# A change to a kernel

A Trainium2 kernel in Tile for eight cores. Each change is traced through the code before it is run; then its result is given, and at the end why.

## The inputs

From the reference program:

~~~python
kernel_name = 'mk_decoder_preln_d1_seqx_r4_c11409'
~~~

The reference program's inputs, by name, type and shape, before any split over the cores:

~~~text
x: bfloat16 [8, 256, 256]
ctx_768: bfloat16 [8, 256, 192]
L0_attn_W_qkvb: bfloat16 [256, 3088]
L0_attn_W_o: bfloat16 [1024, 256]
L0_attn_ln_g: bfloat16 [256]
L0_attn_ln_b: bfloat16 [256]
L0_xattn_Wq: bfloat16 [256, 1024]
L0_xattn_Wk: bfloat16 [192, 1024]
L0_xattn_Wv: bfloat16 [192, 1024]
L0_xattn_Wout: bfloat16 [1024, 256]
L0_xattn_bout: bfloat16 [256]
L0_ffn_router_w: bfloat16 [256, 8]
L0_ffn_w1: bfloat16 [8, 256, 1024]
L0_ffn_w2: bfloat16 [8, 1024, 256]
~~~

## The kernel

This version passes the check below.

~~~python
import numpy as np
from concourse import mybir
import concourse.bass as bass
BF = mybir.dt.bfloat16
F32 = mybir.dt.float32
U32 = mybir.dt.uint32
AF = mybir.ActivationFunctionType
OP = mybir.AluOpType
AX = mybir.AxisListType
MESH = ("core_a", "core_b", "hbm")
GROUPS = [list(range(8))]
def input_shard_spec():
    return {
        "L0_xattn_Wq": (None, MESH),
        "L0_xattn_Wk": (None, MESH),
        "L0_xattn_Wv": (None, MESH),
        "L0_ffn_w1": (MESH, None, None),
        "L0_ffn_w2": (MESH, None, None),
    }
def _consts():
    import ml_dtypes
    p = np.arange(128)
    t, b = p // 16, p % 16
    same_b = b[:, None] == b[None, :]
    strict = same_b & (t[:, None] < t[None, :])
    incl = same_b & (t[:, None] <= t[None, :])
    same_t = t[:, None] == t[None, :]
    l1 = same_t & (b[:, None] < b[None, :])
    u = t[:, None] < t[None, :]
    blk = np.zeros((128, 2))
    blk[:64, 0] = 1
    blk[64:, 1] = 1
    iota = np.broadcast_to(np.arange(1, 257), (128, 256))
    cb = np.concatenate([np.eye(128), -1.0 * strict, incl, blk, l1, u, same_t, np.ones((128, 128)), iota], axis=1)
    cf = np.concatenate([
        np.eye(128), np.ones((128, 128)),
        np.broadcast_to(np.arange(8), (128, 8)),
        1 + p[:, None] + 128 * np.arange(16)[None, :],
        np.broadcast_to(256.0 * np.arange(8) + 1, (128, 8)),
    ], axis=1)
    spread = np.zeros((8, 4, 2, 64))
    for h in range(8):
        spread[h, h // 2, h % 2] = 1
    own = np.zeros((8, 128, 256), np.float32)
    for c in range(8):
        m = np.zeros((2, 8, 8))
        m[:, :, c] = 1
        own[c, :, :128] = m.reshape(1, 128)
        m = np.zeros((2, 8, 8))
        m[:, c, :] = 1
        own[c, :, 128:] = m.reshape(1, 128)
    return (cb.astype(ml_dtypes.bfloat16), cf.astype(np.float32), own, spread.reshape(8, 512).astype(ml_dtypes.bfloat16))
def kernel(tc, ins, outs):
    nc = tc.nc
    out = outs[0]
    EPS = 1e-5
    GAP_LN = 9
    LAG = 2
    SM = 1.5 / float(np.sqrt(128.0))
    KN2 = (60.0 / (16.0 * SM)) ** 2
    cb_np, cf_np, own_np, cs_np = _consts()
    cb_d = nc.inline_tensor(cb_np)
    cf_d = nc.inline_tensor(cf_np)
    own_d = nc.inline_tensor(own_np)
    cs_d = nc.inline_tensor(cs_np)
    pid_a = nc.sync.partition_id()
    import contextlib
    import itertools
    with contextlib.ExitStack() as es:
        P = lambda name, bufs=1: es.enter_context(tc.sbuf_pool(name=name, bufs=bufs))
        wp = P("weights")
        st = P("state")
        tmp = P("tmp", 2)
        tmp3 = P("tmp3", 4)
        tmp1 = P("tmp1", 1)
        psS = es.enter_context(tc.psum_pool(name="psS", bufs=3))
        psO = es.enter_context(tc.psum_pool(name="psO", bufs=3))
        psM = es.enter_context(tc.psum_pool(name="psM", bufs=2))
        cur = {"p": "s"}
        def M(name, dt=F32, n=512, tag=None):
            tag = tag or cur["p"]
            pool = {"s": psS, "o": psO, "m": psM}[tag]
            return pool.tile([128, n], dt, name=name, tag=tag)
        zero = wp.tile([128, 512], BF, name="zero")
        nc.vector.memset(zero[:], 0.0)
        ones1 = wp.tile([1, 512], BF, name="ones1")
        nc.vector.memset(ones1[:], 1.0)
        neg1 = wp.tile([128, 1], F32, name="neg1")
        nc.vector.memset(neg1[:], -1.0)
        xt = [st.tile([128, 256], BF, name=f"xt{g}") for g in range(2)]
        def load_x(g):
            src = ins["x"][:, 128 * g:128 * g + 128, :].rearrange("t (b r) d -> t b r d", r=8)
            nc.sync.dma_start(out=xt[g][:], in_=src[:, :, bass.ds(pid_a, 1), :].rearrange("t b o d -> t (b o) d"))
        load_x(0)
        idt = wp.tile([128, 128], BF, name="idt")
        nc.scalar.dma_start(out=idt[:], in_=cb_d[:, 0:128])
        wqkv = [wp.tile([128, 2, 1544], BF, name=f"wqkv{hf}") for hf in range(2)]
        wsrc = ins["L0_attn_W_qkvb"].rearrange("(k p) n -> p k n", p=128)
        cm = wp.tile([128, 258], BF, name="cm")
        ctx = wp.tile([128, 16, 192], BF, name="ctx")
        csrc = ins["ctx_768"].rearrange("b s c -> (b s) c").rearrange("(p j) c -> p j c", j=16)
        for hf in range(2):
            for k in range(2):
                nc.sync.dma_start(out=wqkv[hf][:, k, :], in_=wsrc[:, k, 1544 * hf:1544 * hf + 1544])
            if hf == 0:
                nc.sync.dma_start(out=cm[:], in_=cb_d[:, 128:386])
        nc.sync.dma_start(out=ctx[:], in_=csrc)
        load_x(1)
        cb = wp.tile([128, 768], BF, name="cb")
        nc.sync.dma_start(out=cb[:], in_=cb_d[:, 386:1154])
        cf = wp.tile([128, 288], F32, name="cf")
        nc.sync.dma_start(out=cf[:], in_=cf_d[:, :])
        spread = wp.tile([8, 512], BF, name="spread")
        nc.sync.dma_start(out=spread[:], in_=cs_d[:, :])
        vecs = wp.tile([128, 3, 256], BF, name="vecs")
        for i, nme in enumerate(("L0_attn_ln_g", "L0_attn_ln_b", "L0_xattn_bout")):
            nc.sync.dma_start(out=vecs[:, i], in_=ins[nme].rearrange("(o n) -> o n", o=1).to_broadcast([128, 256]))
        wkv = wp.tile([96, 2, 2, 128], BF, name="wkv")
        for i, nme in enumerate(("L0_xattn_Wk", "L0_xattn_Wv")):
            nc.sync.dma_start(out=wkv[:, :, i], in_=ins[nme].rearrange("(k p) n -> p k n", p=96))
        wo = wp.tile([128, 8, 256], BF, name="wo")
        nc.sync.dma_start(out=wo[:], in_=ins["L0_attn_W_o"].rearrange("(k p) n -> p k n", p=128))
        wq = wp.tile([128, 2, 128], BF, name="wq")
        nc.sync.dma_start(out=wq[:], in_=ins["L0_xattn_Wq"].rearrange("(k p) n -> p k n", p=128))
        wout = wp.tile([128, 8, 256], BF, name="wout")
        nc.sync.dma_start(out=wout[:], in_=ins["L0_xattn_Wout"].rearrange("(k p) n -> p k n", p=128))
        rw = wp.tile([128, 2, 8], BF, name="rw")
        nc.sync.dma_start(out=rw[:], in_=ins["L0_ffn_router_w"].rearrange("(k p) n -> p k n", p=128))
        w1 = wp.tile([128, 2, 1024], BF, name="w1")
        nc.sync.dma_start(out=w1[:], in_=ins["L0_ffn_w1"][0].rearrange("(k p) n -> p k n", p=128))
        w2 = wp.tile([128, 8, 256], BF, name="w2")
        nc.sync.dma_start(out=w2[:], in_=ins["L0_ffn_w2"][0].rearrange("(k p) n -> p k n", p=128))
        own = wp.tile([128, 256], F32, name="own")
        nc.sync.dma_start(out=own[:], in_=own_d[bass.ds(pid_a, 1)].rearrange("o p n -> (o p) n"))
        rwc = wp.tile([128, 2, 8], F32, name="rwc")
        ident = idt[:]
        maskT = cm[:, 0:256]
        blk2 = cm[:, 256:258]
        L1m, Um, STm = cb[:, 0:128], cb[:, 128:256], cb[:, 256:384]
        ones_b = cb[:, 384:512]
        iota = cb[:, 512:768]
        identf = cf[:, 0:128]
        ones_f = cf[:, 128:256]
        iota8 = cf[:, 256:264]
        slotid = cf[:, 264:280]
        mh = wp.tile([128, 1], F32, name="mh")
        nc.gpsimd.memset(mh[:], -0.5)
        mhalf = mh[:]
        def center_router():
            pc = M("prw", tag="o")
            for k in range(2):
                nc.tensor.matmul(pc[:, 0:8], lhsT=ones_b, rhs=rw[:, k, :], start=(k == 0), stop=(k == 1))
            mn = wp.tile([128, 8], F32, name="rwmean")
            nc.vector.tensor_scalar(mn[:], pc[:, 0:8], 1.0 / 256, None, OP.mult)
            nc.vector.tensor_tensor(rwc[:], rw[:], mn[:].unsqueeze(1).to_broadcast([128, 2, 8]), OP.subtract)
        def rstd_of(src, nm):
            s6 = tmp.tile([128, 6], F32, name=f"s6{nm}", tag=f"s6{nm[-1]}")
            nc.vector.bn_stats(s6[:], src)
            mv = tmp.tile([128, 2], F32, name=f"mv{nm}", tag=f"mv{nm[-1]}")
            nc.vector.bn_aggr(mv[:], s6[:])
            ve = tmp.tile([128, 1], F32, name=f"ve{nm}", tag=f"ve{nm[-1]}")
            nc.vector.tensor_scalar(ve[:], mv[:, 1:2], EPS, None, OP.add)
            rs = tmp.tile([128, 1], F32, name=f"rs{nm}", tag=f"rs{nm[-1]}")
            nc.gpsimd.tensor_tensor(rs[:], ve[:], mhalf, OP.pow)
            return mv[:, 0:1], rs[:]
        h32 = [st.tile([128, 256], F32, name=f"h32{g}") for g in range(2)]
        hT = [st.tile([128, 2, 128], BF, name=f"hT{g}") for g in range(2)]
        phi = [[st.tile([128, 8, 128], BF, name=f"phi{g}{hf}") for hf in range(2)] for g in range(2)]
        Y = [[st.tile([128, 512], BF, name=f"Y{g}{hf}") for hf in range(2)] for g in range(2)]
        AT = [st.tile([128, 16, 256], BF, name=f"AT{g}", tag=f"AT{g}") for g in range(2)]
        gam = [[st.tile([128, 8], F32, name=f"gam{g}{hf}") for hf in range(2)] for g in range(2)]
        rmB = [[st.tile([128, 512], BF, name=f"rmB{g}{hf}") for hf in range(2)] for g in range(2)]
        x1 = [st.tile([128, 256], F32, name=f"x1{g}") for g in range(2)]
        x1nT = [st.tile([128, 2, 128], BF, name=f"x1nT{g}") for g in range(2)]
        xall = [st.tile([128, 8, 2, 128], BF, name=f"xall{g}") for g in range(2)]
        w4 = [wqkv[hf][:].rearrange("p k (h c) -> p k h c", c=193) for hf in range(2)]
        wqk = [wp.tile([128, 2, 2, 512], BF, name=f"wqk{hf}") for hf in range(2)]
        def run(gen):
            for _ in gen:
                pass
        def wqk_copy(hf, k, kq, eng):
            off = 64 - 64 * kq
            eng(wqk[hf][:, k, kq, :].rearrange("p (h c) -> p h c", c=64), w4[hf][:, k, :, off:off + 64])
        def transpose_to(dst, src_bf, nm):
            pt = M(f"pt{nm}", BF, 1024)
            for k in range(2):
                nc.tensor.transpose(pt[:, 128 * k:128 * k + 128], src_bf[:, 128 * k:128 * k + 128], ident)
            return nc.vector.tensor_copy(dst[:].rearrange("p k n -> p (k n)"), pt[:, :256])
        def fw_ln(g):
            s6 = tmp.tile([128, 6], F32, name=f"s6a{g}", tag=f"s6{g}")
            nc.vector.bn_stats(s6[:], xt[g][:])
            yield
            mv = tmp.tile([128, 2], F32, name=f"mva{g}", tag=f"mv{g}")
            nc.vector.bn_aggr(mv[:], s6[:])
            yield
            ve = tmp.tile([128, 1], F32, name=f"vea{g}", tag=f"ve{g}")
            nc.vector.tensor_scalar(ve[:], mv[:, 1:2], EPS, None, OP.add)
            rs = tmp.tile([128, 1], F32, name=f"rsa{g}", tag=f"rs{g}")
            nc.gpsimd.tensor_tensor(rs[:], ve[:], mhalf, OP.pow)
            yield
            hb = tmp1.tile([128, 256], BF, name=f"hb{g}", tag=f"hb{g}")
            nc.vector.tensor_scalar(hb[:], xt[g][:], mv[:, 0:1], rs[:], OP.subtract, OP.mult)
            nc.gpsimd.tensor_scalar(h32[g][:], xt[g][:], mv[:, 0:1], rs[:], OP.subtract, OP.mult)
            yield
            transpose_to(hT[g], hb, f"h{g}")
        def fw_front(g, hf, kqs=(0, 1)):
            for kq in kqs:
                pk = M(f"pk{g}{hf}{kq}")
                nc.tensor.matmul(pk[:], lhsT=ones1[:, 0:128], rhs=ones1[:], start=True, stop=True, skip_group_check=True)
                if g == 0:
                    yield
                for jj in range(4):
                    for k in range(2):
                        nc.tensor.matmul(pk[:, 128 * jj:128 * jj + 128], lhsT=wqk[hf][:, k, kq, 128 * jj:128 * jj + 128], rhs=hT[g][:, k, :], start=False, stop=True, skip_group_check=True)
                e1 = tmp.tile([128, 512], F32, name=f"e1{g}{hf}{kq}", tag=f"e1{g}")
                nc.scalar.activation(e1[:], pk[:], AF.Exp, bias=neg1[:])
                nc.vector.scalar_tensor_tensor(phi[g][hf][:, 4 * kq:4 * kq + 4, :].rearrange("p b n -> p (b n)"), e1[:], 1.0, pk[:], OP.min, OP.max)
                yield
        def fw_beta(g, hf):
            sb = M(f"sb{g}{hf}")
            for k in range(2):
                nc.tensor.matmul(sb[:, 0:8], lhsT=hT[g][:, k, :], rhs=w4[hf][:, k, :, 192], start=(k == 0), stop=(k == 1))
            be = tmp.tile([128, 8], F32, name=f"be{g}{hf}", tag=f"be{g}")
            nc.scalar.activation(be[:], sb[:, 0:8], AF.Tanh, scale=0.5)
            yield
            sm = M(f"sm{g}{hf}")
            for j in range(8):
                nc.tensor.matmul(sm[:, 2 * j:2 + 2 * j], lhsT=phi[g][hf][:, j, :], rhs=blk2, start=True, stop=True)
            nk = tmp.tile([128, 16], F32, name=f"nk{g}{hf}", tag=f"nk{g}")
            nc.vector.tensor_copy(nk[:], sm[:, 0:16])
            rr = rrs[g, hf] = tmp.tile([128, 16], F32, name=f"rr{g}{hf}", tag=f"rr{g}")
            nc.vector.reciprocal(rr[:], nk[:])
            nc.vector.scalar_tensor_tensor(be[:], be[:], 1.0, rr[:, 0:8], OP.add, OP.mult)
            nc.vector.scalar_tensor_tensor(gam[g][hf][:], be[:], 0.5, rr[:, 0:8], OP.mult, OP.mult)
            nks[g, hf] = nk
        def fw_v(g, hf):
            pv = M(f"pv{g}{hf}")
            for k in range(2):
                nc.tensor.matmul(pv[:], lhsT=hT[g][:, k, :], rhs=w4[hf][:, k, :, 128:192], start=(k == 0), stop=(k == 1))
            yield
            nc.vector.tensor_tensor(Y[g][hf][:].rearrange("p (h d) -> p h d", d=64), pv[:].rearrange("p (h d) -> p h d", d=64),
                                    nks[g, hf][:, 0:8].unsqueeze(2).to_broadcast([128, 8, 64]), OP.mult)
        nks = {}
        apool = {}
        rrs = {}
        def fw_gram(g, hf):
            for jj in range(2):
                yield
                pg = [M(f"pg{g}{hf}{jj}{r}", tag=("m" if g else None)) for r in range(2)]
                for q in range(2):
                    j = 2 * jj + q
                    for r in range(2):
                        ph = phi[g][hf][64 * r:64 * r + 64]
                        nc.tensor.matmul(pg[r][:, 256 * q:256 * q + 256].rearrange("p (a n) -> p a n", a=2), lhsT=ph[:, j, :],
                                         rhs=ph.rearrange("p (a j) n -> p a j n", a=2)[:, :, j, :], start=True, stop=True)
                for r in range(2):
                    for q in range(2):
                        hh = 2 * (2 * jj + q) + r
                        h = 8 * hf + hh
                        if r == 1 and hf + jj + q < 3:
                            raw = tmp.tile([128, 256], BF, name=f"raw{g}{h}", tag=f"raw{g}")
                            nc.scalar.activation(raw[:], pg[r][:, 256 * q:256 * q + 256], AF.Copy, scale=gam[g][hf][:, hh:hh + 1])
                            apool[g] = (nc.vector if g else nc.gpsimd).tensor_tensor(AT[g][:, h, :], raw[:], maskT, OP.mult)
                        else:
                            nc.vector.scalar_tensor_tensor(AT[g][:, h, :], pg[r][:, 256 * q:256 * q + 256], gam[g][hf][:, hh:hh + 1], maskT, OP.mult, OP.mult)
        def fw_scale(g, hf, rr):
            run(fw_scale2(g, hf, rr))
        def fw_scale2(g, hf, rr):
            pr = M(f"pr{g}{hf}")
            nc.tensor.transpose(pr[:8, 0:128], rr[:, 8:16], identf)
            rT = tmp1.tile([8, 128], BF, name=f"rT{g}{hf}", tag=f"rT{g}")
            nc.vector.tensor_scalar(rT[:], pr[:8, 0:128], 0.125, None, OP.mult)
            yield
            yield
            pb = M(f"pb{g}{hf}")
            for j in range(4):
                nc.tensor.matmul(pb[:, 128 * j:128 * j + 128], lhsT=spread[:, 128 * j:128 * j + 128], rhs=rT[:], start=True, stop=True)
            nc.scalar.copy(rmB[g][hf][:], pb[:])
        def fw_iter(g, f, it, nch):
            w = 1024 // nch
            fn = [tmp.tile([128, w], BF, name=f"f{g}{it}{c}", tag=f"f{g}{c}") for c in range(nch)]
            pfs = []
            for c in range(nch):
                pf = M(f"pf{g}{it}{c}", tag="so"[c % 2])
                pfs.append(pf)
                yv = Y[g][c * w // 512][:, (c * w) % 512:(c * w) % 512 + w]
                onact = c % 2
                if onact:
                    nc.tensor.matmul(pf[:, :w], lhsT=ident, rhs=yv, start=True, stop=True, skip_group_check=True)
                for hh in range(w // 64):
                    h = c * (w // 64) + hh
                    mm = nc.tensor.matmul(pf[:, 64 * hh:64 * hh + 64], lhsT=AT[g][:, h, 0:128], rhs=f[c][:, 64 * hh:64 * hh + 64],
                                     start=not onact, stop=True, skip_group_check=True)
                if onact:
                    nc.scalar.copy(fn[c][:], pf[:, :w])
                else:
                    nc.vector.tensor_tensor(fn[c][:], yv, pf[:, :w], OP.add)
            return fn, mm
        def fw_back(g, f, nch):
            w = 1024 // nch
            oT = tmp1.tile([128, 8, 128], BF, name=f"oT{g}", tag=f"oT{g}")
            for c in range(2):
                yield
                po = M(f"po{g}{c}")
                for jj in range(4):
                    for r in range(2):
                        h = 2 * (4 * c + jj) + r
                        o0 = 64 * h % w
                        nc.tensor.matmul(po[64 * r:64 * r + 64, 128 * jj:128 * jj + 128], lhsT=f[64 * h // w][:, o0:o0 + 64], rhs=AT[g][:, h, 128:256], start=True, stop=True, skip_group_check=True)
                nc.vector.tensor_tensor(oT[:, 4 * c:4 * c + 4].rearrange("p a b -> p (a b)"), po[:], rmB[g][c][:], OP.mult)
            for _ in range(2):
                yield
            pa = M(f"pa{g}")
            for j in range(8):
                nc.tensor.matmul(pa[:, :256], lhsT=oT[:, j, :], rhs=wo[:, j, :], start=(j == 0), stop=(j == 7))
            y = tmp1.tile([128, 256], F32, name=f"y{g}", tag=f"y{g}")
            nc.vector.tensor_tensor(y[:], h32[g][:], pa[:, :256], OP.add)
            mu, rs = rstd_of(y[:], f"b{g}")
            u = tmp1.tile([128, 256], F32, name=f"u{g}", tag=f"u{g}")
            nc.vector.scalar_tensor_tensor(u[:], y[:], mu, vecs[:, 0], OP.subtract, OP.mult)
            xb = tmp1.tile([128, 256], F32, name=f"xb{g}", tag=f"xb{g}")
            with tc.issue_after(apool[0].ins):
                nc.gpsimd.tensor_tensor(xb[:], xt[g][:], vecs[:, 1], OP.add)
            nc.vector.scalar_tensor_tensor(x1[g][:], u[:], rs, xb[:], OP.mult, OP.add)
            mu, rs = rstd_of(x1[g][:], f"c{g}")
            xn = tmp1.tile([128, 256], BF, name=f"xn{g}", tag=f"xn{g}")
            nc.vector.tensor_scalar(xn[:], x1[g][:], mu, rs, OP.subtract, OP.mult)
            for _ in range(GAP_LN):
                yield
            transpose_to(x1nT[g], xn, f"x{g}")
            with tc.collective(replica_groups=GROUPS, shared_outs=[xall[g][:]], sems=1) as cc:
                n = cc.remote_dma_broadcast_einops(xall[g][:], x1nT[g][:], remote_sem=cc.sems[0], repeat="R p k n -> S p R k n")
                cc.wait_inc(cc.sems[0], n, acquire=[xall[g][:]])
        ctxT = [st.tile([128, 2048], BF, name=f"ctxT{k}", tag=f"ctxT{k}") for k in range(2)]
        KT = st.tile([128, 2048], BF, name="KT")
        V = st.tile([128, 16, 129], BF, name="V")
        nc.gpsimd.memset(V[:, :, 128:129], 1.0)
        def ctx_t():
            for jj in range(4):
                for k in range(2):
                    pt = M(f"pc{jj}{k}", BF, 1024, tag="m")
                    for q in range(4):
                        nc.tensor.transpose(pt[:96, 128 * q:128 * q + 128], ctx[:, 4 * jj + q, 96 * k:96 * k + 96], ident)
                    nc.scalar.copy(ctxT[k][:96, 512 * jj:512 * jj + 512], pt[:96, :512])
                    yield
        def kproj():
            for c in range(4):
                pk = M(f"pkk{c}", tag="m")
                for k in range(2):
                    nc.tensor.matmul(pk[:], lhsT=wkv[:, k, 0], rhs=ctxT[k][:96, 512 * c:512 * c + 512], start=(k == 0), stop=(k == 1))
                nc.scalar.copy(KT[:, 512 * c:512 * c + 512], pk[:])
                yield
        def vproj():
            for c in range(4):
                pk = M(f"pvv{c}", tag="o")
                for q in range(4):
                    j = 4 * c + q
                    for k in range(2):
                        nc.tensor.matmul(pk[:, 128 * q:128 * q + 128], lhsT=ctxT[k][:96, 128 * j:128 * j + 128], rhs=wkv[:, k, 1], start=(k == 0), stop=(k == 1))
                nc.scalar.copy(V[:, 4 * c:4 * c + 4, 0:128], pk[:].rearrange("p (a b) -> p a b", a=4))
                yield
        sno = [st.tile([128, 16], BF, name=f"sno{g}") for g in range(2)]
        reo = [st.tile([128, 8, 16], BF, name=f"reo{g}") for g in range(2)]
        for g in range(2):
            nc.gpsimd.memset(sno[g][:], 0.0)
        def guard():
            pm = M("pgm", tag="m")
            for k in range(2):
                nc.tensor.matmul(pm[:, :128], lhsT=wq[:, k, :], rhs=wq[:, k, :], start=(k == 0), stop=(k == 1))
            gm = tmp1.tile([128, 128], BF, name="gm", tag="gm")
            nc.scalar.copy(gm[:], pm[:, :128])
            kks = []
            for c in range(4):
                yield
                pk = M(f"pgk{c}", tag="m")
                nc.tensor.matmul(pk[:], lhsT=gm[:], rhs=KT[:, 512 * c:512 * c + 512], start=True, stop=True)
                kk = tmp1.tile([128, 512], BF, name=f"kk{c}", tag=f"kk{c}")
                nc.vector.tensor_tensor(kk[:], pk[:], KT[:, 512 * c:512 * c + 512], OP.mult)
                kks.append(kk)
            yield
            pn = M("pgn", tag="m")
            for c in range(4):
                for q in range(4):
                    nc.tensor.matmul(pn[:, 4 * c + q:4 * c + q + 1], lhsT=kks[c][:, 128 * q:128 * q + 128], rhs=ones_b[:, 0:1], start=True, stop=True, skip_group_check=True)
            km = tmp1.tile([128, 1], F32, name="km", tag="km")
            nc.vector.reduce_max(km[:], pn[:, 0:16], axis=AX.X)
            fl = tmp1.tile([128, 1], BF, name="fl", tag="fl")
            nc.vector.tensor_scalar(fl[:], km[:], KN2, None, OP.is_ge)
            yield
            pz = M("pgz", tag="m")
            nc.tensor.matmul(pz[:, 0:1], lhsT=ones_b, rhs=fl[:], start=True, stop=True)
            for g in range(2):
                nc.vector.tensor_scalar(sno[g][:, 8:9], pz[:, 0:1], 0.5, None, OP.is_ge)
        aT = [st.tile([128, 8, 128], BF, name=f"aT{g}") for g in range(2)]
        aR = [st.tile([128, 8, 128], BF, name=f"aR{g}") for g in range(2)]
        def qproj(g):
            qT = tmp1.tile([128, 2, 512], BF, name=f"qT{g}", tag=f"qT{g}")
            for c in range(2):
                pq = M(f"pq{g}{c}")
                for k in range(2):
                    nc.tensor.matmul(pq[:].rearrange("p (r n) -> p r n", r=4), lhsT=wq[:, k, :], rhs=xall[g][:, 4 * c:4 * c + 4, k, :], start=(k == 0), stop=(k == 1))
                nc.scalar.copy(qT[:, c], pq[:])
            return qT
        lastpr = [None]
        def attn(g, qT):
            po = [M(f"po{g}{b}", tag="o") for b in range(3)]
            for b in range(3):
                nc.tensor.matmul(po[b][:, 0:387], lhsT=zero[:, 0:128], rhs=zero[:, 0:387], start=True, stop=True, skip_group_check=True)
            prs = {}
            def scores(n):
                j, c = n // 2, n % 2
                pS = M(f"pS{g}{j}{c}", tag="s")
                nc.tensor.matmul(pS[:], lhsT=KT[:, 128 * j:128 * j + 128], rhs=qT[:, c, :], start=True, stop=True)
                prs[n] = lastpr[0] = tmp3.tile([128, 512], BF, name=f"pr{g}{j}{c}", tag="pr")
                nc.scalar.activation(prs[n][:], pS[:], AF.Exp, scale=SM)
            for n in range(LAG):
                scores(n)
            for n in range(32):
                if n + LAG < 32:
                    scores(n + LAG)
                j, c = n // 2, n % 2
                for rr in range(4):
                    r = 4 * c + rr
                    nc.tensor.matmul(po[r // 3][:, 129 * (r % 3):129 * (r % 3) + 129], lhsT=prs[n][:, 128 * rr:128 * rr + 128], rhs=V[:, j, :], start=False, stop=True, skip_group_check=True)
                yield
            rl = tmp.tile([128, 8], F32, name=f"rl{g}", tag=f"rl{g}")
            for b in range(3):
                nr = 3 if b < 2 else 2
                pv = po[b][:, 0:129 * nr].rearrange("p (r n) -> p r n", n=129)
                nc.vector.reciprocal(rl[:, 3 * b:3 * b + nr], pv[:, :, 128])
                if b == 2:
                    for r in range(6, 8):
                        nc.scalar.activation(aT[g][:, r, :], pv[:, r - 6, 0:128], AF.Copy, scale=rl[:, r:r + 1])
                    continue
                nc.vector.tensor_tensor(aT[g][:, 3 * b:3 * b + nr, :], pv[:, :, 0:128], rl[:, 3 * b:3 * b + nr].unsqueeze(2).to_broadcast([128, nr, 128]), OP.mult)
            exchange(g)
        def exchange(g):
            with tc.collective(replica_groups=GROUPS, shared_outs=[aR[g][:]], sems=1) as cc:
                n = cc.remote_dma_broadcast_einops(aR[g][:], aT[g][:], remote_sem=cc.sems[0], rearrange="R p S n -> S p R n")
                cc.wait_inc(cc.sems[0], n, acquire=[aR[g][:]])
        def attn_max(g):
            cur["p"] = "s"
            qT = tmp1.tile([128, 2, 512], BF, name=f"qT{g}", tag=f"qT{g}")
            for c in range(2):
                pq = M(f"fq{g}{c}")
                for k in range(2):
                    nc.tensor.matmul(pq[:].rearrange("p (r n) -> p r n", r=4), lhsT=wq[:, k, :], rhs=xall[g][:, 4 * c:4 * c + 4, k, :], start=(k == 0), stop=(k == 1))
                nc.vector.tensor_copy(qT[:, c], pq[:])
            for r in range(8):
                q = qT[:, r // 4, 128 * (r % 4):128 * (r % 4) + 128]
                m4 = tmp.tile([128, 4], F32, name=f"m4{g}{r}", tag="m4")
                for c in range(4):
                    pS = M(f"fS{g}{r}{c}")
                    nc.tensor.matmul(pS[:], lhsT=q, rhs=KT[:, 512 * c:512 * c + 512], start=True, stop=True)
                    nc.vector.reduce_max(m4[:, c:c + 1], pS[:], axis=AX.X)
                nb = tmp.tile([128, 1], F32, name=f"nb{g}{r}", tag="nb")
                nc.vector.reduce_max(nb[:], m4[:], axis=AX.X)
                nc.vector.tensor_scalar(nb[:], nb[:], -SM, None, OP.mult)
                po = M(f"fo{g}{r}", tag="o")
                for c in range(4):
                    pS = M(f"fT{g}{r}{c}")
                    nc.tensor.matmul(pS[:], lhsT=q, rhs=KT[:, 512 * c:512 * c + 512], start=True, stop=True)
                    pr = tmp3.tile([128, 512], BF, name=f"fp{g}{r}{c}", tag="pr")
                    nc.scalar.activation(pr[:], pS[:], AF.Exp, bias=nb[:], scale=SM)
                    pt = M(f"ft{g}{r}{c}", BF, 1024, tag="m")
                    for b in range(4):
                        nc.tensor.transpose(pt[:, 128 * b:128 * b + 128], pr[:, 128 * b:128 * b + 128], ident)
                    pT = tmp3.tile([128, 512], BF, name=f"fU{g}{r}{c}", tag="pr")
                    nc.vector.tensor_copy(pT[:], pt[:, 0:512])
                    for b in range(4):
                        nc.tensor.matmul(po[:, 0:129], lhsT=pT[:, 128 * b:128 * b + 128], rhs=V[:, 4 * c + b, :], start=(c + b == 0), stop=(c + b == 6))
                rl = tmp.tile([128, 1], F32, name=f"fl{g}{r}", tag="frl")
                nc.vector.reciprocal(rl[:], po[:, 128:129])
                nc.vector.tensor_scalar(aT[g][:, r, :], po[:, 0:128], rl[:], None, OP.mult)
            exchange(g)
        x2 = [st.tile([128, 256], F32, name=f"x2{g}") for g in range(2)]
        gate = [st.tile([128, 1], F32, name=f"gate{g}") for g in range(2)]
        snx = [st.tile([128, 256], BF, name=f"snx{g}") for g in range(2)]
        rex = {}
        fi = [st.tile([128, 1], F32, name=f"fi{g}") for g in range(2)]
        def warm(n, rhs, name, tag="m"):
            pw = M(name, tag=tag)
            for _ in range(n):
                nc.tensor.matmul(pw[:], lhsT=zero[:, 0:128], rhs=rhs, start=True, stop=True)
        def post(g):
            rex[g] = st.tile([128, 8, 256], BF, name=f"rex{g}", tag=f"rex{g}")
            xb = tmp1.tile([128, 256], F32, name=f"xc{g}", tag=f"xb{g}")
            nc.gpsimd.tensor_tensor(xb[:], x1[g][:], vecs[:, 2], OP.add)
            aX = tmp1.tile([128, 8, 128], BF, name=f"aX{g}", tag=f"oT{g}")
            for hf in range(2):
                paT = M(f"paT{g}{hf}", BF, 1024)
                for h in range(4):
                    nc.tensor.transpose(paT[:, 128 * h:128 * h + 128], aR[g][:, 4 * hf + h, :], ident)
                (nc.scalar.copy if hf else nc.vector.tensor_copy)(aX[:, 4 * hf:4 * hf + 4].rearrange("p a b -> p (a b)"), paT[:, 0:512])
            yield
            yield
            px = M(f"px{g}")
            for h in range(8):
                nc.tensor.matmul(px[:, :256], lhsT=aX[:, h, :], rhs=wout[:, h, :], start=(h == 0), stop=(h == 7))
            nc.vector.tensor_tensor(x2[g][:], xb[:], px[:, :256], OP.add)
            yield
            yield
            pt = M(f"ptf{g}")
            xT = tmp1.tile([128, 256], F32, name=f"xT{g}", tag=f"xT{g}")
            for k in range(2):
                nc.tensor.transpose(pt[:, 128 * k:128 * k + 128], x2[g][:, 128 * k:128 * k + 128], identf)
            nc.scalar.copy(xT[:], pt[:, :256])
            yield
            pL = M(f"pL{g}")
            for k in range(2):
                nc.tensor.matmul(pL[:, 0:8], lhsT=xT[:, 128 * k:128 * k + 128], rhs=rwc[:, k, :], start=(k == 0), stop=(k == 1))
            mu, rs = rstd_of(x2[g][:], f"d{g}")
            m8 = tmp.tile([128, 8], F32, name=f"m8{g}", tag=f"m8{g}")
            nc.vector.max(m8[:], pL[:, 0:8])
            i8 = tmp.tile([128, 8], U32, name=f"i8{g}", tag=f"i8{g}")
            nc.vector.max_index(i8[:], m8[:], pL[:, 0:8])
            nc.vector.tensor_copy(fi[g][:], i8[:, 0:1])
            nc.vector.tensor_scalar(sno[g][:, 0:8], iota8, fi[g][:], None, OP.is_equal)
            nc.vector.tensor_scalar(snx[g][:], x2[g][:], mu, rs, OP.subtract, OP.mult)
            with tc.collective(replica_groups=GROUPS, shared_outs=[reo[g][:], rex[g][:]], sems=2) as cc:
                n0 = cc.remote_dma_broadcast_einops(reo[g][:], sno[g][:], remote_sem=cc.sems[0], repeat="R p n -> S p R n")
                n1 = cc.remote_dma_broadcast_einops(rex[g][:], snx[g][:], remote_sem=cc.sems[1], repeat="R p n -> S p R n")
                cc.wait_inc(cc.sems[0], n0, acquire=[reo[g][:]])
                cc.wait_inc(cc.sems[1], n1, acquire=[rex[g][:]])
            nm = tmp.tile([128, 1], F32, name=f"nm{g}", tag=f"nm{g}")
            nc.vector.tensor_scalar(nm[:], m8[:, 0:1], -1.0, rs, OP.mult, OP.mult)
            ex = tmp.tile([128, 8], F32, name=f"ex{g}", tag=f"ex{g}")
            se = tmp.tile([128, 1], F32, name=f"se{g}", tag=f"se{g}")
            nc.scalar.activation(ex[:], pL[:, 0:8], AF.Exp, bias=nm[:], scale=rs, accum_out=se[:])
            nc.vector.reciprocal(gate[g][:], se[:])
            if g == 1:
                gd = tmp.tile([128, 8], F32, name="gd", tag=f"gd{g}")
                nc.scalar.activation(gd[:], ex[:], AF.Gelu_apprx_tanh)
        def moe(load_flag):
            OH = [reo[g][:, :, 0:8] for g in range(2)]
            tot = [tmp1.tile([128, 8], BF, name=f"tot{g}", tag=f"tot{g}") for g in range(2)]
            t1 = tmp1.tile([128, 128], F32, name="t1", tag="t1")
            oo = tmp1.tile([128, 128], F32, name="oo", tag="oo")
            pp = M("pp")
            pg = [pp[:, 64 * g:64 * g + 64].rearrange("p (r e) -> p r e", e=8) for g in range(2)]
            pa = pp[:, 0:128].rearrange("p (i e) -> p i e", e=8)
            v3 = lambda tl, g: tl[:, 64 * g:64 * g + 64].rearrange("p (r e) -> p r e", e=8)
            kw = dict(stop=True, skip_group_check=True)
            for g in range(2):
                with nc.allow_low_precision("small integer counts are exact in bf16"):
                    nc.vector.reduce_sum(tot[g][:], OH[g].rearrange("p r e -> p e r"), axis=AX.X)
                if g == 0:
                    nc.tensor.matmul(pa, lhsT=Um, rhs=tot[0][:].unsqueeze(1).to_broadcast([128, 16, 8]), start=True, **kw)
                    nc.tensor.matmul(pg[1], lhsT=STm, rhs=tot[0][:].unsqueeze(1).to_broadcast([128, 8, 8]), start=False, **kw)
                if g == 1 and load_flag:
                    warm(9, zero[:], "warm3")
                for r in range(7):
                    nc.tensor.matmul(pg[g][:, r + 1:, :], lhsT=ident, rhs=OH[g][:, r:r + 1, :].to_broadcast([128, 7 - r, 8]), start=False, **kw)
                nc.tensor.matmul(pg[g], lhsT=L1m, rhs=tot[g][:].unsqueeze(1).to_broadcast([128, 8, 8]), start=False, **kw)
                if g == 1:
                    nc.tensor.matmul(pa, lhsT=Um, rhs=tot[1][:].unsqueeze(1).to_broadcast([128, 16, 8]), start=False, **kw)
                nc.vector.tensor_tensor(v3(t1, g), OH[g], v3(own, g), OP.mult)
                nc.gpsimd.tensor_tensor(v3(oo, g), OH[g], v3(own[:, 128:256], g), OP.mult)
            pos = tmp1.tile([128, 128], F32, name="pos", tag="pos")
            nc.scalar.copy(pos[:], pp[:, 0:128])
            t2 = tmp1.tile([128, 128], F32, name="t2", tag="t2")
            nc.vector.scalar_tensor_tensor(t2[:], pp[:, 0:128], 1.0, t1[:], OP.add, OP.mult)
            pe = tmp1.tile([128, 16], F32, name="pe", tag="pe")
            nc.vector.reduce_sum(pe[:], t2[:].rearrange("p (i e) -> p i e", e=8), axis=AX.X)
            npe = tmp1.tile([128, 16], F32, name="npe", tag="npe")
            nc.gpsimd.tensor_scalar(npe[:], pe[:], -1.0, None, OP.mult)
            sel = st.tile([128, 16, 256], BF, name="sel", tag="AT0")
            onact = (5, 9, 13)
            for i in range(16):
                if i in onact:
                    ab = tmp.tile([128, 256], BF, name=f"ab{i}", tag="ab")
                    nc.scalar.activation(ab[:], iota, AF.Abs, bias=npe[:, i:i + 1])
                    nc.scalar.activation(sel[:, i, :], ab[:], AF.Relu, scale=-1.0, bias=1.0)
                else:
                    lastsel = nc.vector.tensor_scalar(sel[:, i, :], iota, pe[:, i:i + 1], None, OP.is_equal)
            if load_flag:
                warm(5, zero[:], "warm4")
            pX = [M(f"pX{k}", tag="o") for k in range(2)]
            for i in range(16):
                for k in range(2):
                    nc.tensor.matmul(pX[k][:, :256], lhsT=rex[i // 8][:, i % 8, 128 * k:128 * k + 128], rhs=sel[:, i, :], start=(i == 0), stop=(i == 15))
            xin = tmp1.tile([128, 2, 256], BF, name="xin", tag="xin")
            nc.vector.tensor_copy(xin[:, 0], pX[0][:, :256])
            nc.scalar.copy(xin[:, 1], pX[1][:, :256])
            bad = None
            if load_flag:
                fs = tmp1.tile([128, 1], F32, name="fs", tag="fs")
                nc.vector.reduce_sum(fs[:], reo[1][:, :, 8], axis=AX.X)
                fsi = tmp1.tile([128, 1], mybir.dt.int32, name="fsi", tag="fsi")
                nc.vector.tensor_copy(fsi[:], fs[:])
                bad = nc.values_load(fsi[0:1, 0:1], min_val=0, max_val=8)
            nc.gpsimd.tensor_tensor(oo[:], pos[:], oo[:], OP.mult)
            gi = tmp1.tile([128, 2], F32, name="gi", tag="gi")
            with tc.issue_after(lastsel.ins):
                nc.vector.tensor_reduce(gi[:], oo[:].rearrange("p (g j) -> p g j", g=2), axis=AX.X, op=OP.add)
            gb = tmp1.tile([128, 2], F32, name="gb", tag="gb")
            nc.vector.tensor_scalar(gb[:], gi[:], 256.0, 8192.0, OP.is_ge, OP.mult)
            nc.vector.tensor_tensor(gi[:], gi[:], gb[:], OP.add)
            dg = tmp1.tile([128, 2, 128], F32, name="dg", tag="dg")
            for g in range(2):
                nc.vector.tensor_scalar(gb[:, g:g + 1], fi[g][:], 256.0, 1.0, OP.mult, OP.add)
                nc.vector.tensor_tensor(gi[:, g:g + 1], gi[:, g:g + 1], gb[:, g:g + 1], OP.add)
                nc.vector.tensor_scalar(dg[:, g], identf, gi[:, g:g + 1], None, OP.mult)
            pG = M("pG", tag="m")
            nc.tensor.matmul(pG[:, :256], lhsT=ones_f, rhs=dg[:].rearrange("p g n -> p (g n)"), start=True, stop=True)
            gidx = tmp1.tile([128, 256], mybir.dt.float16, name="gidx", tag="gidx")
            nc.vector.tensor_copy(gidx[:], pG[:, :256])
            selT = st.tile([128, 16, 256], BF, name="selT", tag="AT1")
            for i in list(range(0, 16, 2)) + list(range(1, 16, 2)):
                nc.vector.tensor_scalar(selT[:, i, :], gidx[:], slotid[:, i:i + 1], None, OP.is_equal)
            yall = [st.tile([128, 8, 256], BF, name=f"yall{sb}", tag=f"ctxT{sb}") for sb in range(2)]
            hid = [tmp1.tile([128, 8, 128], BF, name=f"hid{sb}", tag=f"hid{sb}") for sb in range(2)]
            ysb = [tmp1.tile([128, 256], BF, name=f"ysb{sb}", tag=f"ysb{sb}") for sb in range(2)]
            for sb in range(2):
                for fb in range(2):
                    pH = M(f"pH{sb}{fb}")
                    for q in range(4):
                        f0 = 128 * (4 * fb + q)
                        for k in range(2):
                            nc.tensor.matmul(pH[:, 128 * q:128 * q + 128], lhsT=w1[:, k, f0:f0 + 128], rhs=xin[:, k, 128 * sb:128 * sb + 128], start=(k == 0), stop=(k == 1))
                    nc.scalar.activation(hid[sb][:, 4 * fb:4 * fb + 4, :].rearrange("p a b -> p (a b)"), pH[:], AF.Gelu_apprx_tanh)
            for sb in range(2):
                pY = M(f"pY{sb}", tag="m")
                for f in range(8):
                    nc.tensor.matmul(pY[:, :256], lhsT=hid[sb][:, f, :], rhs=w2[:, f, :], start=(f == 0), stop=(f == 7))
                nc.scalar.copy(ysb[sb][:], pY[:, :256])
            with tc.collective(replica_groups=GROUPS, shared_outs=[yall[0][:], yall[1][:]], sems=2) as cc:
                ns = [cc.remote_dma_broadcast_einops(yall[sb][:], ysb[sb][:], remote_sem=cc.sems[sb], repeat="R p n -> S p R n") for sb in range(2)]
                for sb in range(2):
                    cc.wait_inc(cc.sems[sb], ns[sb], acquire=[yall[sb][:]])
            fin = [tmp1.tile([128, 256], BF, name=f"fin{g}", tag=f"fin{g}") for g in range(2)]
            fall = [st.tile([128, 8, 256], BF, name=f"fall{g}", tag=f"rex{g}") for g in range(2)]
            if load_flag:
                warm(6, zero[:], "warm5")
            pF = [M(f"pF{g}") for g in range(2)]
            for sb in range(2):
                for g in range(2):
                    for i in range(8):
                        nc.tensor.matmul(pF[g][:, :256], lhsT=selT[:, 2 * i + sb, 128 * g:128 * g + 128], rhs=yall[sb][:, i, :], start=(sb == 0 and i == 0), stop=(sb == 1 and i == 7))
                    if sb:
                        nc.vector.scalar_tensor_tensor(fin[g][:], pF[g][:, :256], gate[g][:], x2[g][:], OP.mult, OP.add)
            with tc.collective(replica_groups=GROUPS, shared_outs=[fall[0][:], fall[1][:]], sems=2) as cc:
                ns = [cc.remote_dma_broadcast_einops(fall[g][:], fin[g][:], remote_sem=cc.sems[g], repeat="R p n -> S p R n") for g in range(2)]
                for g in range(2):
                    cc.wait_inc(cc.sems[g], ns[g], acquire=[fall[g][:]])
            for g in range(2):
                dst = out[:, 128 * g:128 * g + 128, :].rearrange("t (b r) d -> t b (r d)", r=8)
                (nc.sync if g else nc.scalar).dma_start(out=dst, in_=fall[g][:].rearrange("p r d -> p (r d)"))
            return bad
        def zip_run(a, b, ta, tb, start=0):
            for n, _ in enumerate(a):
                if n >= start:
                    cur["p"] = tb
                    next(b, None)
                cur["p"] = ta
            cur["p"] = tb
            run(b)
            cur["p"] = ta
        sc1 = []
        def pause(n):
            for _ in range(n):
                yield
        def h1_rest():
            f = Y[1]
            ch = [chain(c) for c in range(2)]
            next(gr[1][0], None)
            yield
            next(gr[1][1])
            yield
            next(gr[1][1])
            yield
            next(ch[0])
            yield
            next(gr[1][1], None)
            yield
            next(ch[0])
            yield
            n = 0
            for k in range(8):
                for _ in range(1 + k % 2):
                    next(ch[1 - n % 2], None)
                    n += 1
                if k in (4, 6):
                    run(sc1[k // 2 - 2])
                yield
            for x in ch:
                run(x)
            run(sc1[0])
            run(sc1[1])
            f = fin_f
            for _ in fw_back(1, f, 2):
                yield
        fin_f = [None, None]
        def chain(c):
            f = Y[1][c]
            for it in range(7):
                t = tmp.tile([128, 512], BF, name=f"f1{it}{c}", tag=f"f1{c}")
                pf = M(f"pf1{it}{c}")
                for hh in range(8):
                    nc.tensor.matmul(pf[:, 64 * hh:64 * hh + 64], lhsT=AT[1][:, 8 * c + hh, 0:128], rhs=f[:, 64 * hh:64 * hh + 64], start=True, stop=True, skip_group_check=True)
                nc.vector.tensor_tensor(t[:], Y[1][c][:], pf[:], OP.add)
                f = fin_f[c] = t
                yield
        def use(tag, gen, n=1):
            old, cur["p"] = cur["p"], tag
            for _ in range(n):
                next(gen, None)
            cur["p"] = old
        fr = [[[fw_front(0, hf, (kq,)) for kq in range(2)] for hf in range(2)], [fw_front(1, hf) for hf in range(2)]]
        fb = [[fw_beta(g, hf) for hf in range(2)] for g in range(2)]
        fv = [[fw_v(g, hf) for hf in range(2)] for g in range(2)]
        ln = [fw_ln(g) for g in range(2)]
        ct, kp, vp, gd = ctx_t(), kproj(), vproj(), guard()
        gr = [[fw_gram(g, hf) for hf in range(2)] for g in range(2)]
        VC, SC = nc.vector.tensor_copy, nc.scalar.copy
        E = mybir.EngineType
        with tc.manual_schedule(engines={E.PE, E.Activation, E.DVE, E.Pool}):
            use("s", fr[0][0][0])
            use("s", fr[0][0][1])
            warm(10, zero[:], "warm0")
            use("s", ln[0], 5)
            for k in range(2):
                wqk_copy(0, k, 0, VC)
                wqk_copy(0, k, 1, SC)
            wqk_copy(1, 0, 0, VC)
            use("s", fr[0][0][0])
            use("s", fr[0][0][1])
            use("o", fb[0][0])
            use("o", fv[0][0])
            use("m", fr[0][1][0])
            use("m", fr[0][1][1])
            warm(3, zero[:], "warm6", "s")
            wqk_copy(1, 1, 0, SC)
            wqk_copy(1, 1, 1, VC)
            wqk_copy(1, 0, 1, VC)
            use("o", fb[0][0])
            use("m", fr[0][1][0])
            use("o", fv[0][0])
            use("s", gr[0][0], 2)
            use("m", fr[0][1][1])
            use("o", fb[0][1])
            use("s", gr[0][0])
            use("o", fv[0][1])
            use("o", fb[0][1])
            use("s", gr[0][1], 2)
            use("o", fv[0][1])
            use("m", ct, 2)
            use("s", gr[0][1])
            use("m", ct, 1)
            cur["p"] = "s"
            f = [Y[0][c // 2][:, 256 * (c % 2):256 * (c % 2) + 256] for c in range(4)]
            sc = [fw_scale2(0, hf, rrs[0, hf]) for hf in range(2)]
            for it in range(7):
                f, mm = fw_iter(0, f, it, 4)
                if it <= 5:
                    use("m", ct)
                if it >= 1:
                    use("m", sc[(it - 1) // 3])
                use("m", ln[1], 1)
        with tc.manual_schedule(engines={E.PE}):
            bk = fw_back(0, f, 4)
            use("s", bk, 3)
            use("m", kp, 2)
            use("s", bk, 2)
            use("m", kp, 2)
            center_router()
            use("m", fr[1][0], 2)
            use("o", fb[1][0])
            use("o", vp, 2)
            next(gd)
            use("s", fr[1][1], 2)
            run(bk)
            use("o", fb[1][1])
            use("o", vp, 3)
            use("o", fv[1][0])
            use("o", fb[1][0])
            use("o", fv[1][0])
            use("o", fv[1][1])
            use("o", fb[1][1])
            use("o", fv[1][1])
            sc1 += [fw_scale2(1, hf, rrs[1, hf]) for hf in range(2)]
            use("m", gr[1][0], 2)
            use("s", sc1[0])
            use("s", sc1[1])
            cur["p"] = "s"
            q0 = qproj(0)
            zip_run(attn(0, q0), h1_rest(), "s", "m")
            use("m", gd, 2)
            q1 = qproj(1)
            zip_run(attn(1, q1), itertools.chain(gd, pause(2), post(0)), "s", "m", 1)
            cur["p"] = "s"
            warm(9, lastpr[0][:], "warm1")
            for n, _ in enumerate(post(1)):
                if n in (1, 3, 4):
                    warm(2 if n == 1 else 1, zero[:], f"warm2{n}")
            bad = moe(True)
        with tc.If(bad > 0):
            for g in range(2):
                attn_max(g)
            for g in range(2):
                run(post(g))
            moe(False)
~~~

## The check

Each version is built for the chip and then run in the instruction-level simulator with its race detector on. The run must end, and the outputs must be finite and agree with the reference within bounds. A version can fail by a data race, a semaphore race, a deadlock, NaN or inf, wrong values, a read of memory that it has not written, or a refusal by the build. The simulator fills memory that was never written with NaN and refuses most reads of bytes that still belong to an earlier tile. Tile gives a tile its slot at its first write; tiles of one tag take their slots in the order in which the code first writes them, while other ready work may be reordered; a deadlock over slots is found when the kernel is built. The race detector takes semaphore waits and drains, with what follows from them, as order. Queue order serves between TensorE's matmuls and transposes, except in the row-tile case below; on another engine it does not order a compute instruction's write after an earlier compute instruction's read, whatever the distance. It also counts as data races, when nothing orders them, two engines on one PSUM bank and 32-partition quadrant, reads included; two matmuls from different row tiles of one tiling mode into one bank and quadrant; and two Pool instructions in which different Q7 cores both read or both write the same 16 partitions, the cores being counted from each operand's start partition. A wait on an engine's compute instruction covers its earlier compute instructions. Most reads of SBUF or PSUM bytes last written under another tensor's name are refused, padding included.

## Change 1, to the kernel above

~~~diff
--- before.py
+++ after.py
@@ -214,7 +214,10 @@
                         nc.tensor.matmul(pk[:, 128 * jj:128 * jj + 128], lhsT=wqk[hf][:, k, kq, 128 * jj:128 * jj + 128], rhs=hT[g][:, k, :], start=False, stop=True, skip_group_check=True)
                 e1 = tmp.tile([128, 512], F32, name=f"e1{g}{hf}{kq}", tag=f"e1{g}")
                 nc.scalar.activation(e1[:], pk[:], AF.Exp, bias=neg1[:])
-                nc.vector.scalar_tensor_tensor(phi[g][hf][:, 4 * kq:4 * kq + 4, :].rearrange("p b n -> p (b n)"), e1[:], 1.0, pk[:], OP.min, OP.max)
+                if g == 0:
+                    yield
+                with after_xn(g):
+                    nc.vector.scalar_tensor_tensor(phi[g][hf][:, 4 * kq:4 * kq + 4, :].rearrange("p b n -> p (b n)"), e1[:], 1.0, pk[:], OP.min, OP.max)
                 yield
         def fw_beta(g, hf):
             sb = M(f"sb{g}{hf}")
@@ -230,6 +233,8 @@
             nc.vector.tensor_copy(nk[:], sm[:, 0:16])
             rr = rrs[g, hf] = tmp.tile([128, 16], F32, name=f"rr{g}{hf}", tag=f"rr{g}")
             nc.vector.reciprocal(rr[:], nk[:])
+            if g == 0 and hf == 1:
+                yield
             nc.vector.scalar_tensor_tensor(be[:], be[:], 1.0, rr[:, 0:8], OP.add, OP.mult)
             nc.vector.scalar_tensor_tensor(gam[g][hf][:], be[:], 0.5, rr[:, 0:8], OP.mult, OP.mult)
             nks[g, hf] = nk
@@ -243,6 +248,9 @@
         nks = {}
         apool = {}
         rrs = {}
+        xn_i = []
+        def after_xn(g):
+            return tc.issue_after(xn_i[0].ins) if g else contextlib.nullcontext()
         def fw_gram(g, hf):
             for jj in range(2):
                 yield
@@ -268,7 +276,7 @@
         def fw_scale2(g, hf, rr):
             pr = M(f"pr{g}{hf}")
             nc.tensor.transpose(pr[:8, 0:128], rr[:, 8:16], identf)
-            rT = tmp1.tile([8, 128], BF, name=f"rT{g}{hf}", tag=f"rT{g}")
+            rT = tmp1.tile([8, 128], BF, name=f"rT{g}{hf}", tag=f"rT{g}{hf}")
             nc.vector.tensor_scalar(rT[:], pr[:8, 0:128], 0.125, None, OP.mult)
             yield
             yield
@@ -324,7 +332,7 @@
             nc.vector.scalar_tensor_tensor(x1[g][:], u[:], rs, xb[:], OP.mult, OP.add)
             mu, rs = rstd_of(x1[g][:], f"c{g}")
             xn = tmp1.tile([128, 256], BF, name=f"xn{g}", tag=f"xn{g}")
-            nc.vector.tensor_scalar(xn[:], x1[g][:], mu, rs, OP.subtract, OP.mult)
+            xn_i.append(nc.vector.tensor_scalar(xn[:], x1[g][:], mu, rs, OP.subtract, OP.mult))
             for _ in range(GAP_LN):
                 yield
             transpose_to(x1nT[g], xn, f"x{g}")
@@ -338,7 +346,7 @@
         def ctx_t():
             for jj in range(4):
                 for k in range(2):
-                    pt = M(f"pc{jj}{k}", BF, 1024, tag="m")
+                    pt = M(f"pc{jj}{k}", BF, 1024)
                     for q in range(4):
                         nc.tensor.transpose(pt[:96, 128 * q:128 * q + 128], ctx[:, 4 * jj + q, 96 * k:96 * k + 96], ident)
                     nc.scalar.copy(ctxT[k][:96, 512 * jj:512 * jj + 512], pt[:96, :512])
@@ -663,8 +671,10 @@
         def h1_rest():
             f = Y[1]
             ch = [chain(c) for c in range(2)]
+            next(sc1[0])
             next(gr[1][0], None)
             yield
+            next(sc1[1])
             next(gr[1][1])
             yield
             next(gr[1][1])
@@ -717,12 +727,14 @@
         with tc.manual_schedule(engines={E.PE, E.Activation, E.DVE, E.Pool}):
             use("s", fr[0][0][0])
             use("s", fr[0][0][1])
-            warm(10, zero[:], "warm0")
+            warm(8, zero[:], "warm0")
             use("s", ln[0], 5)
             for k in range(2):
                 wqk_copy(0, k, 0, VC)
                 wqk_copy(0, k, 1, SC)
             wqk_copy(1, 0, 0, VC)
+            use("s", fr[0][0][0])
+            use("s", fr[0][0][1])
             use("s", fr[0][0][0])
             use("s", fr[0][0][1])
             use("o", fb[0][0])
@@ -735,25 +747,29 @@
             wqk_copy(1, 0, 1, VC)
             use("o", fb[0][0])
             use("m", fr[0][1][0])
+            use("m", fr[0][1][1])
+            use("m", fr[0][1][0])
+            use("m", fr[0][1][1])
+            use("s", gr[0][0], 2)
+            use("o", fb[0][1])
+            warm(3, zero[:], "warm8", "o")
+            use("o", fb[0][1])
             use("o", fv[0][0])
-            use("s", gr[0][0], 2)
-            use("m", fr[0][1][1])
+            use("s", gr[0][0])
             use("o", fb[0][1])
-            use("s", gr[0][0])
             use("o", fv[0][1])
-            use("o", fb[0][1])
+            use("o", fv[0][1])
             use("s", gr[0][1], 2)
-            use("o", fv[0][1])
-            use("m", ct, 2)
-            use("s", gr[0][1])
-            use("m", ct, 1)
+            warm(2, zero[:], "warm9", "o")
+            use("m", gr[0][1])
+            use("o", ct, 1)
+            warm(3, zero[:], "warm10", "o")
             cur["p"] = "s"
             f = [Y[0][c // 2][:, 256 * (c % 2):256 * (c % 2) + 256] for c in range(4)]
             sc = [fw_scale2(0, hf, rrs[0, hf]) for hf in range(2)]
             for it in range(7):
                 f, mm = fw_iter(0, f, it, 4)
-                if it <= 5:
-                    use("m", ct)
+                use("m", ct)
                 if it >= 1:
                     use("m", sc[(it - 1) // 3])
                 use("m", ln[1], 1)
@@ -763,15 +779,16 @@
             use("m", kp, 2)
             use("s", bk, 2)
             use("m", kp, 2)
-            center_router()
             use("m", fr[1][0], 2)
             use("o", fb[1][0])
             use("o", vp, 2)
-            next(gd)
+            run(bk)
+            use("o", vp)
             use("s", fr[1][1], 2)
-            run(bk)
             use("o", fb[1][1])
             use("o", vp, 3)
+            use("m", gd)
+            center_router()
             use("o", fv[1][0])
             use("o", fb[1][0])
             use("o", fv[1][0])
@@ -780,8 +797,6 @@
             use("o", fv[1][1])
             sc1 += [fw_scale2(1, hf, rrs[1, hf]) for hf in range(2)]
             use("m", gr[1][0], 2)
-            use("s", sc1[0])
-            use("s", sc1[1])
             cur["p"] = "s"
             q0 = qproj(0)
             zip_run(attn(0, q0), h1_rest(), "s", "m")
~~~

### Trace

1. The diff, hunk by hunk.
 - `fw_front`: one more `yield` for g=0 between the Exp and the `scalar_tensor_tensor`; that DVE instruction goes under `after_xn(g)`.
 - `fw_beta`: one more `yield` for g=0, hf=1, after `rr`.
 - `xn_i` and `after_xn` are new.
 - `rT` gets one tag per (g, hf).
 - `xn_i.append(...)` wraps the `xn` write.
 - `ctx_t` takes its PSUM tag from `cur["p"]` instead of fixed "m".
 - `h1_rest` runs the first steps of `sc1[0]` and `sc1[1]`.
 - warm0 goes from 10 to 8, and warm8, warm9 and warm10 are new.
 - The first schedule block and the middle PE schedule are reordered; `center_router`, `run(bk)` and the first `gd` step move.

2. `fw_front` for g=0 now stops after the ones matmul, after the Exp, and after the DVE write. `fr[0][0][0]` and `fr[0][0][1]` are each advanced before warm0, after `wqk_copy(1, 0, 0, VC)`, and once more. That is three each, so all of `phi[0][0]` is written before the second `fb[0][0]` step reads it. `fr[0][1][0]` and `[1]` are advanced once before warm6, then in the order matmul0, matmul1, write0, write1: three each. Their second steps read all four parts of `wqk[1]`, whose copies `(1,0,0)`, `(1,1,0)`, `(1,1,1)`, `(1,0,1)` all stand earlier. Nothing is left unwritten.

3. Does the longer life of `e1` exhaust its slots? Tag `e10` has two. e1 000 and 001 fill them, and their readers follow in the code before e1 010 is written. The pair 010, 011 behaves alike. PSUM "s" holds pk000 and pk001; warm0 takes the third slot, and `pth0` comes next while both pk tiles still wait for `hT`. The passing code has the same holdings there, so a freed slot is handed out rather than a strict rotation. warm0 has no reader and frees after its matmuls. This closes without a cycle.

4. `fw_beta(0,1)` now needs three advances. The block gives `fb[0][1]` before warm8, after warm8, and after the third `gr[0][0]` step: three. The second writes `nk` and `rr` from `phi[0][1]`, complete by step 2. The third writes `gam[0][1]` and sets `nks[0,1]`. Then `fv[0][1]` twice makes pv and Y, with `nks[0,1]` present. `gr[0][1]` follows, reading `gam`. `rrs[0,1]` is set before `sc` is built. `fb[0][0]` has two steps and sets `nks[0,0]` on its second; the second `fv[0][0]` step comes later and fills `Y[0][0]` before `fw_iter`.

5. Can warm8 or sm01 block on an "o" slot while pv00 is held longer? Three slots: sb00 freed by tanh, pv00 held until Y, sm00 freed by its copy, sb01 freed by tanh, warm8 freed by its own matmuls, sm01 freed by `nk`. At most pv00 plus two others are live, and each releasing instruction precedes the next claim in its engine's order. DVE runs nk01 and then Y00, and neither needs a PE instruction placed after it. Given that freed slots are reused (step 3), there is no deadlock.

6. `gr[0][0]` is advanced 2+1: an empty step, jj=0, jj=1. `gr[0][1]` is 2 in "s" and 1 in "m". For g=0 the pg tag is `cur["p"]`, so its last pair takes both "m" slots; pk010 and pk011 were released by their DVE writes. The readers come at once in code, on ACT and DVE. The last Pool multiply still sets `apool[0]`.

7. `ctx_t` has eight units. One runs in "o", then `use("m", ct)` on each of seven iterations: eight. Every ctxT column is written before kproj or vproj. Before the change nine advances were given, the ninth merely ending the generator, so the totals agree. The "o" tile is a [128,1024] bf16 bank, 2 KiB, equal to the f32 tiles. The ScalarE copy frees it before the iterations need it.

8. `sc[0]` gets it=1,2,3 and `sc[1]` it=4,5,6: three each, so `rmB[0]` is complete. The rT tags add two tiles of 256 payload bytes per partition; growth is small. Two live `rT` tiles of g=1 now have separate slots.

9. Does `xn_i[0]` exist when `after_xn(1)` indexes it? `fw_back` yields at c=0, c=1, twice more, and then in the GAP_LN loop. `use("s", bk, 3)` and `use("s", bk, 2)` are five advances; the fifth runs pa through xn and appends. `use("m", fr[1][0], 2)` comes afterwards. For g=1 there is no new yield, so two advances cover both kq. `contextlib` is imported in the kernel; `nullcontext` serves g=0.

10. Can the edge to xn close a cycle? The g=1 write waits on xn, which needs pa, `h32[0]`, `rmB[0]` and xb. All their PE work precedes fr[1] in PE order, and xb hangs on `apool[0]` in the first block. pk100 and pk101 hold both "m" slots until xn is done, while the next PE work uses "o" and then "s" for `x1nT[0]`. kproj is already issued. The xn write needs nothing from pk10x. No cycle.

11. vproj is advanced 2+1+3; four are needed. `use("m", gd)` writes `gm` before the later `gd` steps read it. `center_router` is traced before post, so `rwc` is written before pL reads it. Its "o" tile is freed by `rwmean`, with no dependence on later attention. The remaining fb/fv order for g=1 still sets `nks` before the Y step.

12. `sc1` exists before `zip_run` starts `h1_rest`, which takes pr10 in "m", then gr[1][0]'s last pair, then pr11. Every "m" slot is freed by DVE or ACT reads (rT, AT) that await no later PE work, since `rT` no longer shares a slot. `run(sc1[0])` at k=4 and `run(sc1[1])` at k=6 write `rmB[1]` before `fw_back(1)`. The later repeated `run` calls find exhausted generators.

13. New operands: warm matmuls read `zero`, memset at the start; no new engine-memory pairing appears. Tile adds the semaphores across engines for the PSUM banks, and warm tiles have only TensorE writers, ordered by its queue, as the Trainium skill's PSUM page says: matmul writes land in issue order.

14. Weighing: no certain fault was found. The riskiest places are pv00 held across warm8 and sm01, closed by the tanh and `nk` releases preceding each claim, and the xn edge, closed by the fifth `bk` advance standing before `fr[1][0]`. The forecast is that the version passes.

Verdict before the run: it passes the check (chance of passing: 87 in 100).

### Result

The version passed the check.

## Why change 1 passed

A near version deadlocked:

~~~text
concourse.bass_interp.DeadlockException: Deadlock detected!
Tile rT11_1032 (needed by I-1033, InstTensorScalarPtr from kernel.py::280) is waiting for a slot of tag 'rT1' of pool 'tmp1' (bufs=1); all of that tag's slots are held by rT10_1006.
Tile pg1101_1043 (needed by I-1045, InstMatmult from kernel.py::262) is waiting for a slot of tag 'm' of pool 'psM' (bufs=2); all of that tag's slots are held by pg1100_1042, pr11_1030.
If the tiles on a line above must be live at the same time, raise bufs= for their tag or give some of them another tag.
[cut]
~~~

From that version to this one:

~~~diff
--- before.py
+++ after.py
@@ -277,5 +277,5 @@
             pr = M(f"pr{g}{hf}")
             nc.tensor.transpose(pr[:8, 0:128], rr[:, 8:16], identf)
-            rT = tmp1.tile([8, 128], BF, name=f"rT{g}{hf}", tag=f"rT{g}")
+            rT = tmp1.tile([8, 128], BF, name=f"rT{g}{hf}", tag=f"rT{g}{hf}")
             nc.vector.tensor_scalar(rT[:], pr[:8, 0:128], 0.125, None, OP.mult)
             yield
~~~

The riskiest place is the start of `h1_rest`, where `next(sc1[0])` and `next(sc1[1])` now open both scale generators long before either is finished. Each first step writes an `rT`; the `pb` matmuls that read it come only with `run(sc1[0])` at k=4 and `run(sc1[1])` at k=6; the final runs find both generators exhausted.

The near version differs in one line: `tag=f"rT{g}"`, in pool `tmp1` with bufs=1. There the message shows rT11 waiting for the slot held by rT10. Its writer, the `tensor_scalar` I-1033, is also the reader of pr11, so pr11 keeps an "m" slot. pg1100 holds the other of the two, and pg1101 waits for a slot. The readers that would free rT10 stand later in PE's manual order than pg1101's matmuls, and pg1100 cannot be freed first: `fw_gram` writes the pair in turn, so pg1100's matmul for q=1 stands behind pg1101's first matmul in PE's order, and the reader of that half waits for it. The cut message does not print this last link; it follows from the loop over `q` and `r`.

With `tag=f"rT{g}{hf}"` rT11 has its own slot, the `tensor_scalar` runs, pr11 is released and the "m" tag moves on. The deciding rule, that tiles of one tag share bufs slots, is stated in the message.

On a chip. No chip run of this version is shown, and a pass in the simulator leaves that open.

The trace in hindsight. The forecast was right. Step 12 decided it: it ties the release of the pr tiles to `rT` "no longer" sharing a slot, which is what the near run confirms; step 8 had noted the separate slots. Step 12's order, pr10, then the last pair of `gr[1][0]`, then pr11, is true: `use("m", gr[1][0], 2)` runs that generator to its second yield, so the `next(gr[1][0], None)` in `h1_rest` emits the last pair. It stops short of the pair waiting in the message, pg1100 and pg1101, which belongs to `gr[1][1]` and comes after pr11. One false statement stands in step 3: warm0 does not take the third "s" slot, since `warm` has `tag="m"` by default and the call names no other. The third "s" slot goes to `pth0`, so those holdings do not show that a freed slot is handed out rather than a strict rotation. Step 14 ranks the pv00 hold and the xn edge as riskiest; the near run points to `rT` instead. The pass settles the slot doubts of steps 3, 5 and 10 for this build.

To carry over. To carry over, where two such generators open at once share one slot, the stalled writer also pins the PSUM tile that it reads: when a generator's first step is moved well ahead of its last, check each tile it holds across the yields, and give the two separate slots if work that stands in PE's manual order ahead of the readers that free the shared slot cannot go on without the pinned one.
